# A change to a kernel

A Trainium2 kernel in Tile. Each change is traced through the code before it is run; then its result is given, and at the end why.

## The inputs

From the reference program:

~~~python
kernel_name = 'mk_cond_seq_d4_seqx_r4_e9a80c'
~~~

The reference program's inputs, by name, type and shape:

~~~text
x: float32 [4, 512, 288]
cond_1152: float32 [4, 288]
L0_cond_w_adaln: float32 [288, 1728]
L0_cond_b_adaln: float32 [1728]
L0_cond_w_qkv: float32 [288, 864]
L0_cond_b_qkv: float32 [864]
L0_cond_w_proj: float32 [288, 288]
L0_cond_b_proj: float32 [288]
L0_cond_w_gate: float32 [288, 4]
L0_cond_w1: float32 [4, 288, 1152]
L0_cond_b1: float32 [4, 1152]
L0_cond_w2: float32 [4, 1152, 288]
L0_cond_b2: float32 [4, 288]
L1_cond_W_qkv: float32 [288, 864]
L1_cond_b_qkv: float32 [864]
L1_cond_W_proj: float32 [288, 288]
L1_cond_b_proj: float32 [288]
L1_cond_W_fc1: float32 [288, 1152]
L1_cond_b_fc1: float32 [1152]
L1_cond_W_fc2: float32 [1152, 288]
L1_cond_b_fc2: float32 [288]
L1_cond_W_ada: float32 [288, 1728]
L1_cond_b_ada: float32 [1728]
L2_cond_P: float32 [288, 64]
L2_cond_W: float32 [2016, 288]
L2_cond_b: float32 [2016]
L3_cond_ln1_w: float32 [288]
L3_cond_ln1_b: float32 [288]
L3_cond_wq: float32 [288, 288]
L3_cond_wk: float32 [288, 288]
L3_cond_wv: float32 [288, 288]
L3_cond_wo: float32 [288, 288]
L3_cond_wo_b: float32 [288]
L3_cond_ln2_w: float32 [288]
L3_cond_ln2_b: float32 [288]
L3_cond_fc1_w: float32 [288, 1152]
L3_cond_fc1_b: float32 [1152]
L3_cond_fc2_w: float32 [1152, 288]
L3_cond_fc2_b: float32 [288]
L3_cond_ada_w: float32 [288, 1728]
L3_cond_ada_b: float32 [1728]
~~~

## The kernel

This version passes the check below. Parts that the changes do not touch are left out, as marked.

~~~python
from contextlib import ExitStack
import concourse.bass as bass
import concourse.tile as tile
from concourse import mybir
from concourse.masks import make_identity
from concourse._compat import with_exitstack
F32 = mybir.dt.float32
I32 = mybir.dt.int32
AF = mybir.ActivationFunctionType
ALU = mybir.AluOpType
AX = mybir.AxisListType
PSUM = bass.MemoryType.PSUM
B, T, C = 4, 512, 288
P = 128
NT = T // P
KC, CP = 3, 96
MC, RR = 2, 32
CR = (MC + 1) * P
H, D, DP = 16, 18, 32
NG, GH = 4, 4
HC = P // D
OR = 64
FF = 1152
NF = FF // P
FW = 3
E = 4
HB = B // 2
HT = HB * NT
SW = 256
NS = 2 * HB * T // SW + E - 1
# ... lines 31 to 36 stand in the diff
NTAYLOR = 8
WR = 256
TINY = 1e-37
@with_exitstack
def kernel_body(ctx: ExitStack, tc: tile.TileContext, a: dict, out: bass.AP):
    nc = tc.nc
    cst = ctx.enter_context(tc.tile_pool(name="cst", bufs=1))
    wt = ctx.enter_context(tc.tile_pool(name="wt", bufs=1))
    stream = ctx.enter_context(tc.tile_pool(name="stream", bufs=3))
    bgp = ctx.enter_context(tc.tile_pool(name="bgp", bufs=2))
    small = ctx.enter_context(tc.tile_pool(name="small", bufs=4))
    act = ctx.enter_context(tc.tile_pool(name="act", bufs=2))
    psum = ctx.enter_context(tc.tile_pool(name="psum", bufs=1, space=PSUM))
    banks = {"sc": 4, "de": 3}
    def bank(tag, name):
        return psum.tile([P, 512], F32, tag=tag, name=name, bufs=banks[tag])
    def misc(name):
        return bank("de", name)
    last = [None]
    def mm(*args, **kwargs):
        ins = nc.tensor.matmul(*args, **kwargs).ins
        if last[0] is not None:
            ordered(ins, last[0])
        last[0] = ins
# ... lines 61 to 68 left out
    queues = {nc.sync: "SP", nc.scalar: "ACT"}
    def take(engine, instruction):
        taken[engine] = instruction.ins
    def beside_of(engine, instruction):
        if engine in taken:
            ordered(instruction.ins, taken[engine])
    def in_turn(engine, instruction):
        beside_of(engine, instruction)
        take(engine, instruction)
    ident = cst.tile([P, P], F32, tag="ident", name="ident")
    make_identity(nc, ident)
# ... lines 80 to 83 left out
    earlier = cst.tile([P, E, E], F32, tag="earlier", name="earlier")
# ... lines 85 to 100 left out
    def counted(name, n, step, base=0, along=0):
        whole = act.tile([P, (MC + 1) * FW * P], I32, tag="rt", name=f"{name}i", bufs=1)
        nc.gpsimd.iota(
            whole[:, 0:n], pattern=[[step, n]], base=base, channel_multiplier=along
        )
        t = cst.tile([P, n], F32, tag=name, name=name)
        nc.gpsimd.tensor_copy(t, whole[:, 0:n])
        return t
    lanes = counted("lanes", P, 1)
    tiles = counted("tiles", 2 * NS1 + 1, P)
    slots = counted("slots", NS1, 1)
    fulls = counted("fulls", 2 * HB * T // SW, SW)
    rows3 = counted("rows3", FW, 1, along=FW)
    tokens = counted("tokens", 2 * HT, P, along=1)
    av = psum.tile([P, 512], F32, tag="av", name="av")
    nc.vector.memset(av, 0.0)
    maxima = []
    for n in range(2):
        m = cst.tile([P, NT, NG * DP], F32, tag=f"max{n}", name=f"max{n}")
        nc.gpsimd.memset(m, 0.0)
        maxima.append(m)
    cT = cst.tile([CP, KC, B], F32, tag="cT", name="cT")
    nc.sync.dma_start(cT, a["cT"])
    siluT = cst.tile([CP, KC, RR], F32, tag="siluT", name="siluT")
    nc.gpsimd.memset(siluT, 0.0)
    adab0 = small.tile([CP, 6, KC], F32, tag="short6", name="adab0s", bufs=1)
# ... lines 127 to 136 left out
    def full_chunks(dst, src, queue=nc.sync):
        f = 0
        while f < MC * P:
            n = min(P - f % P, CP - f % CP)
            beside_of(
                queues.get(queue),
                last_transfer(queue,
                    dst[f % P : f % P + n, f // P], src[f % CP : f % CP + n, f // CP]
# ... lines 145 to 147 left out
    def remainder(dst, src, rows, queue=nc.sync):
        for r in rows:
            beside_of(
# ... lines 151 to 156 left out
    def short_rows(dst, src, name, queue, got=None):
# ... lines 158 to 160 left out
        if not early:
            got = small.tile([CP, n, KC], F32, tag=f"short{n}", name=f"{name}s", bufs=1)
# ... lines 163 to 169 left out
    def rows_of(t, c, r, cols):
        rows = slice(0, P) if c < MC else slice(r * RR, (r + 1) * RR)
        return t[rows, c, cols]
    def runs(g):
        got = []
# ... lines 175 to 215 left out
    def matrix(t):
        return t[:, 0 : (MC + 1) * FW * P].rearrange("p (m n) -> p m n", m=MC + 1)
# ... lines 218 to 220 left out
        t = wt.tile([P, W1R], F32, tag="w1", name=f"w1_{l}_{n}", bufs=4)
        features(matrix(t), a[f"w1_{l}"][0, n])
        return t
    def second_weights(l):
        b1 = wt.tile([P, NF], F32, tag="b1", name=f"b1_{l}", bufs=2)
        w2 = []
        def part(n):
            f = slice(n * FW, (n + 1) * FW)
            w2.append(wt.tile([P, W2R], F32, tag="w2", name=f"w2_{l}_{n}", bufs=FW))
            to = w2[n][:, 0 : FW * C].rearrange("p (f c) -> p f c", c=C)
# ... lines 231 to 233 left out
        return b1, w2, [lambda n=n: part(n) for n in range(NF // FW)]
# ... lines 235 to 239 left out
    dram = ctx.enter_context(tc.tile_pool(name="dram", bufs=1, space=bass.MemoryType.DRAM))
    by_rows = [(0, 1)]
    gates, shifts, scales = {}, {}, {}
    def modulation(l):
        queue = nc.gpsimd
        bias = wt.tile([P, MC + 1, 6], F32, tag="adab", name=f"adab{l}", bufs=2)
        mod = wt.tile([P, 4, MC + 1, B], F32, tag="mod", name=f"mod{l}", bufs=2)
        gate = wt.tile([B, 2, C], F32, tag="gate", name=f"gate{l}", bufs=2)
        for i in range(2):
            gates[l, i] = dram.tile([B, C], F32, tag=f"gate{l}_{i}", name=f"gates{l}_{i}")
            if (l, i) in by_rows:
                for kept, n in ((shifts, "shift"), (scales, "scale")):
                    kept[l, i] = dram.tile([B, C], F32, tag=f"{n}{l}_{i}", name=f"{n}s{l}_{i}")
        def half(i):
            pieces, whole = [], l > 0 or i > 0
# ... lines 255 to 295 left out
            if (l, i) in by_rows:
                for q, kept in ((1, shifts[l, i]), (2, scales[l, i])):
                    r = slice(q * RR, q * RR + B)
                    for k in range(KC):
                        row = a[f"adab{l}"][:, 3 * i + q - 1, k : k + 1].rearrange("p k -> k p")
                        to = rows[r, k * CP : (k + 1) * CP]
# ... lines 302 to 327 left out
            sh, sc = mod[:, 2 * i, :, :], mod[:, 2 * i + 1, :, :]
# ... lines 329 to 345 left out
    def transposed(src, dst, name, evacuate, n=P):
        for kc in range(KC):
            yield T // 2
            ps = misc(f"{name}_{kc}")
            for t in range(NT):
                mm(
# ... lines 352 to 354 left out
                    is_transpose=True,
# ... lines 356 to 359 left out
    def moments(name, b, eps):
# ... lines 361 to 364 left out
        def step(t):
            beside_of("DVE", nc.vector.bn_stats(st[:, t, :], x[:, b * NT + t, :]))
            nc.vector.bn_aggr(mv[:, t, :], st[:, t, :])
            if t == NT - 1:
                nc.vector.tensor_scalar_add(ve, mv[:, :, 1], eps)
                ins = nc.gpsimd.tensor_tensor(rstd, ve, mhalf, ALU.pow)
# ... lines 371 to 373 left out
    def standardized(l, i, b, eps):
# ... lines 375 to 377 left out
        def scaled(t):
            def one(o, i):
# ... lines 380 to 393 left out
    def laid(xn, hT, l, i, b, mod):
        def evacuate(o, ps, kc):
            take(
                "ACT",
                nc.scalar.activation(
# ... lines 399 to 401 left out
                    bias=mod[:, 2 * i, kc, b : b + 1],
# ... lines 403 to 407 left out
        return pool.tile([P, MC + 1, T], F32, tag="hT", name=name)
# ... lines 409 to 412 left out
        row = gates[l, i][b : b + 1, :]
# ... lines 414 to 447 left out
        w, _ = dots(k, m[0:n, k:C], v[0:n, 0 : C - k], n)
# ... lines 449 to 453 left out
    def reflections():
# ... lines 455 to 464 left out
        ps = bank("de", "psback")
        nc.tensor.matmul(ps[0:RK, 0:C], lhsT=back, rhs=pT[:, 0:C], start=True, stop=True)
        nc.vector.tensor_copy(pT[:, 0:C], ps[0:RK, 0:C])
        for k in range(RK):
            n = RK - k
            def one(name):
# ... lines 471 to 474 left out
            rest, ins = dots(k, tail, tail, n)
# ... lines 476 to 492 left out
    def subspace():
        nc.gpsimd.memset(uT[0:RK], 0.0)
        nc.gpsimd.tensor_copy(uT[0:RK, 0:RK], ident[0:RK, 0:RK])
        kept = dram.tile([RK, C + 2], F32, tag="kept", name="kept")
# ... lines 497 to 514 left out
    def exponential():
        flat = dram.tile([B, RK * RK], F32, tag="flat", name="flat")
        parts, side = RK * RK // WR, 3
        bias = bgp.tile([side * RR, WR], F32, tag="rbias", name="rbias", bufs=1)
        nc.gpsimd.memset(bias, 0.0)
        for first in range(0, parts, side):
            ns = range(first, min(first + side, parts))
            pieces = []
            for q, n in enumerate(ns):
# ... lines 524 to 526 left out
                to = bias[q * RR : q * RR + B]
# ... lines 528 to 567 left out
        ps = turned_round("psup", up)
# ... lines 569 to 586 left out
        ps = turned_round("psm", m)
# ... lines 588 to 619 left out
    inside = [False]
    def tick(both=False):
# ... lines 622 to 624 left out
    def attention(l, w, mod, eps, feed, ticks, hT=None, then=None, also=()):
        name = f"a{l}"
        groups = [(b, g) for b in range(B) for g in range(NG)]
        inside[0] = True
        with ExitStack() as es:
            pool = es.enter_context(tc.tile_pool(name=name, bufs=2))
            hTs, xns, vs, qks, raws, outs, gbs = {}, {}, {}, {}, {}, {}, {}
# ... lines 632 to 738 left out
            def shift(r):
                ps = misc(f"{name}sh{r}")
                m = maxima[r % 2]
                for t in range(NT):
                    mm(
# ... lines 744 to 746 left out
                        is_transpose=True,
# ... lines 748 to 762 left out
            def collect(r):
                b, g = groups[r]
                raw = raws.pop(r)
                if g == 0:
                    for n in ("o", "r"):
                        outs[b, n] = pool.tile(
# ... lines 769 to 781 left out
            def invert(r):
# ... lines 783 to 785 left out
                one = pool.tile([GH, T], F32, tag="one", name=f"{name}one{r}", bufs=1)
# ... lines 787 to 834 left out
            def others(r):
                jobs, steps = {}, [[] for _ in range(2 * NT)]
# ... lines 837 to 867 left out
                if g == 0 and b > 1:
                    jobs["X"] = project(b - 2, 1)
                if r >= feed.loads_from and (r + 1) % feed.loads_every == 0:
                    for k in feed.loads_at:
                        if loads:
                            steps[k].append(loads.pop(0))
                for when, k, step in also:
                    if when == r:
                        steps[k].append(step)
                if r == n - 1:
                    while loads:
                        steps[6].append(loads.pop(0))
                    spaced(feed.begin())
                return jobs, feed.beside(r, jobs, pieces, spaced), steps
            def work_off(jobs, pieces):
                for one in pieces:
                    if one in jobs:
                        next(jobs[one], None)
            def places_of_first():
                for f in range(NF):
                    q = f * feed.width % T
                    if q == 0:
                        n = f * feed.width // T
                        tag = f"qk{n % 2}" if n < 4 else "p"
                        t = pool.tile([P, T], F32, tag=tag, name=f"{name}f{f}", bufs=tags[tag])
                    yield t[:, q : q + feed.width]
# ... lines 894 to 896 left out
            if hT is None:
                xns[0] = at_once(standardized(l, 0, 0, eps))
                first.insert(0, activations(0))
            else:
                hTs[0] = hT
# ... lines 902 to 904 left out
            def started(jobs):
                for kind, job in jobs.items():
                    if kind != "R":
                        next(job)
            jobs, _, steps = others(0)
            jobs["X"], jobs["Y"] = values(0, 0), values(0, 2)
            started(jobs)
            for t, pieces in enumerate(("QQQQ", "QQQQQ", "XXXXX", "YYYYY")):
# ... lines 913 to 915 left out
                work_off(jobs, pieces)
# ... lines 917 to 919 left out
            for r in range(1, n):
                jobs, pieces, steps = others(r)
                started(jobs)
                if r == NG and then is not None:
                    beside.insert(0, then)
                for k in range(gaps):
# ... lines 926 to 934 left out
                    work_off(jobs, pieces.get(k, ""))
                    if k == gaps - 1:
                        for kind, job in jobs.items():
# ... lines 938 to 940 left out
                    some = ticks if r < feed.sorts_from else ticks // 2
                    if k % 2 and (k + 3) % (gaps // some) == 0:
                        tick()
            jobs, _, steps = others(n)
            jobs["A"] = feed.activations()
            started(jobs)
            for k in range(NT + 1):
# ... lines 948 to 951 left out
                work_off(jobs, feed.last_pieces[k])
# ... lines 953 to 959 left out
            inside[0] = False
            hidden = feed.first(places_of_first())
            next(hidden)
            sums(n - 1, 2)
            sums(n - 1, 3)
            drain(hidden)
# ... lines 966 to 969 left out
            rest = feed.third()
            for _ in range(feed.ahead):
                next(rest)
            for t in range(NT // 2):
                drain(project(B - 1, t))
            drain(rest)
    def drain(work):
        for _ in work:
            pass
    def add_gated(y, g, tt, name):
        t = act.tile([P, C], F32, tag="gated", name=name, bufs=3)
        nc.vector.tensor_mul(t, y, g)
# ... lines 982 to 988 stand in the diff
        ahead = 3 * NF
        def __init__(self, name, items):
            self.name, self.items = name, items
            self.hms, self.its, self.streamed = {}, {}, 0
            self.alone = True
        def loads(self, l):
            w1, second = [], []
            self.weights = w1, second
            def first(n):
                w1.append(matrix(first_weights(l, n)))
            def rest(n):
                if n == 0:
                    b1, w2, parts = second_weights(l)
                    second.extend([b1, w2])
                    self.parts = parts
                self.parts[n]()
            parts = range(NF // FW)
            return [lambda n=n: first(n) for n in parts] + [lambda n=n: rest(n) for n in parts]
        def beside(self, r, jobs, pieces, spaced):
            return pieces
        def went(self, columns):
            self.streamed += 0 if self.alone else columns
# ... lines 1011 to 1048 stand in the diff
                ps = bank("de", f"{self.name}o{i}_{t}")
                for f in range(NF):
                    mm(
                        ps[:, 0:C],
                        lhsT=hm[f][:, t * P : (t + 1) * P],
                        rhs=w2(f),
                        start=(f == 0),
                        stop=(f == NF - 1),
                    )
                    self.went(C)
                    if f == NF - 1:
                        self.contract(i, t, ps[:, 0:C])
                    yield
        def first(self, places):
            self.its[0] = self.ready(0)
            self.places = places
            self.hms[0] = [next(places) for _ in range(4)]
            yield from self.hidden([(0, f) for f in range(4)])
        def second(self):
            self.hms[0] += list(self.places)
            yield from self.hidden([(0, f) for f in range(4, 8)])
            yield from self.hidden([(0, 8)])
        def third(self):
            yield from self.contraction(0)
        def breathe(self):
            pass
        def others(self, pool):
            chunks = [(i, f) for i in range(1, self.items) for f in range(NF)]
            tiles = self.width // P
            jobs = []
            self.alone = False
            def run(n):
                while jobs and n > 0:
                    next(jobs[0][1])
                    self.breathe()
                    jobs[0][2] -= 1
# ... lines 1085 to 1104 stand in the diff
    class Dense(Feed):
        pace = 1000
        def __init__(self, l, mod, eps, func, store):
            super().__init__(f"f{l}", B)
            self.l, self.mod = l, mod
            self.eps, self.func, self.store = eps, func, store
            self.b2 = wt.tile([P, C], F32, tag="b2", name=f"{self.name}b2", bufs=2)
            nc.sync.dma_start(self.b2, a[f"b2_{l}"].partition_broadcast(P))
            self.hTs, self.gbs = {}, {}
# ... lines 1114 to 1116 left out
        def activations(self, b=0):
            self.hTs[b] = turned(f"{self.name}hT{b}")
            yield from laid(self.xn, self.hTs[b], self.l, 1, b, self.mod)
        def ready(self, b):
            self.gbs[b] = gate_of(self.l, 1, b)
            w1, (b1, w2) = self.weights
            def bias(f):
                return b1[:, f : f + 1]
            return self.hTs.pop(b), w1, bias, lambda f: row_of(w2, f), self.func
        def event(self, b, f):
            if b + 1 < B and f == 2:
                for step in self.begin(b + 1):
                    step()
            if b + 1 < B and f == 5:
                yield from self.activations(b + 1)
# ... lines 1132 to 1134 left out
            take("DVE", nc.vector.tensor_add(y, ps, self.b2))
            nc.vector.tensor_mul(y, y, self.gbs[b])
            nc.gpsimd.tensor_add(x[:, tt, :], x[:, tt, :], y)
            if self.store:
                nc.sync.dma_start(out[b, t * P : (t + 1) * P, :], x[:, tt, :])
        def finish(self):
            with ExitStack() as es:
# ... lines 1142 to 1148 stand in the diff
        ahead = 14
# ... lines 1150 to 1164 stand in the diff
                return [wt.tile([P] + shape, dtype, tag=f"{tag}{h}", name=f"{tag}{h}") for h in (0, 1)]
            self.rank, self.cw = pair("rank", [HT, E]), pair("cw", [HT, E])
            self.place, self.two = pair("place", [2, HT], I32), pair("two", [2, HT])
            self.wrow, self.token = pair("wrow", [NS1, FW], I32), pair("token", [2 * NS1], I32)
            self.erow = pair("erow", [NS1], I32)
            self.left = wt.tile([P, 5, E], F32, tag="left", name="left")
            self.starts = wt.tile([P, 2 * E + 1], F32, tag="starts", name="starts")
            self.listed = wt.tile([P, 2 * NS], F32, tag="listed", name="listed")
            self.routing = self.sorting()
        def loads(self, l):
            w1c = self.w1c.rearrange("(e p n) c -> e p n c", e=E, n=FW)
            got = [lambda: features(self.wg[:, :, 0:E], a["wgate"])]
            def copied(dst, src):
                got.append(lambda: nc.sync.dma_start(dst, src))
            for e in range(E):
                w1 = a[f"w1_{l}"][e].rearrange("n q k c -> q n k c")
                f = 0
                while f < MC * P:
                    n = min(P - f % P, CP - f % CP)
# ... lines 1184 to 1194 stand in the diff
        def modulated(self, b):
# ... lines 1196 to 1202 stand in the diff
                    t = (self.pool or act).tile(
                        [P, C],
                        F32,
                        tag="mrow" if self.pool else "gated",
                        name=f"{name}{n}",
                        bufs=2 if self.pool else 3,
                    )
                    row = kept[self.l, 1][b : b + 1, :]
                    beside_of("SP", nc.sync.dma_start(t, row.partition_broadcast(P)))
                    rows[n] = t
            def scaled(t):
                o, i = xm[:, t, 0:C], x[:, b * NT + t, :]
                beside_of(
                    "DVE",
                    nc.vector.scalar_tensor_tensor(
                        o, i, mv[:, t, 0:1], rows["sc"], ALU.subtract, ALU.mult
                    ),
                )
# ... lines 1221 to 1232 stand in the diff
        def ranked(self, b):
            name = f"{self.name}r{b}"
            xm, h = self.xb, b // HB
            turn = self.scratch(f"{name}T")
            whole = turn[:, 0 : MC * T].rearrange("p (m t) -> p m t", m=MC)
            rest = turn[:, MC * T : MC * T + P]
            for c in range(MC):
                ps = misc(f"{name}t{c}")
                for t in range(NT):
                    mm(
                        ps[:, t * P : (t + 1) * P],
                        lhsT=xm[:, t, c * P : (c + 1) * P],
                        rhs=ident,
                        is_transpose=True,
# ... lines 1247 to 1249 left out
                take("ACT", nc.scalar.copy(whole[:, c, :], ps))
                yield
            ps = misc(f"{name}t{MC}")
            for t in range(NT):
                mm(
                    ps[t * RR : (t + 1) * RR, 0:P],
                    lhsT=xm[:, t, MC * P : C],
                    rhs=ident,
# ... lines 1258 to 1260 left out
            take("ACT", nc.scalar.copy(rest, ps[:, 0:P]))
            yield
            ps = misc(f"{name}l")
            for c in range(MC + 1):
                for t in range(NT):
                    mm(
                        ps[t * RR : (t + 1) * RR, 0:P],
                        lhsT=rows_of(self.wg, c, t, slice(0, RR)),
                        rhs=whole[:, c, t * P : (t + 1) * P]
                        if c < MC
                        else rest[t * RR : (t + 1) * RR, :],
# ... lines 1272 to 1278 left out
            mm(ps[:, 0:P], lhsT=lT, rhs=ident, is_transpose=True, start=True, stop=True)
            lg = small.tile([P, NT, E], F32, tag="lg", name=f"{name}lg", bufs=2)
            nc.vector.tensor_copy(lg, ps[:, 0:P].rearrange("p (t e) -> p t e", e=RR)[:, :, 0:E])
            q = slice(b % HB * NT, (b % HB + 1) * NT)
            yield from choose(name, lg, self.rank[h][:, q, :], self.cw[h][:, q, :])
        def placed(self, h):
# ... lines 1285 to 1297 left out
            mm(ps[:, 0 : n + E], lhsT=ones, rhs=flat, start=True, stop=False)
            sels = sel.rearrange("p t e -> p (t e)")
            mm(ps[:, 0:n], lhsT=upper, rhs=sels, start=False, stop=True)
# ... lines 1301 to 1306 left out
            def slots_of(o, v, n):
                over = t3("over", [E, 2 * HB * T // SW])[:, :, 0:n]
                shape = [P, E, n]
                nc.vector.tensor_tensor(
                    over,
                    v.unsqueeze(2).to_broadcast(shape),
                    fulls[:, 0:n].unsqueeze(1).to_broadcast(shape),
# ... lines 1314 to 1316 left out
            def before(o, v):
                prior = t3("prior", [E, E])
                nc.vector.tensor_mul(prior, earlier, v.unsqueeze(1).to_broadcast(wide4))
# ... lines 1320 to 1323 left out
            if h == 0:
                taken, a_ = t3("taken", [E]), t3("a", [E])
                nc.vector.tensor_scalar_add(left, count, 1.0 - SW)
                slots_of(used, left, HB * T // SW)
# ... lines 1328 to 1330 left out
                nc.vector.scalar_tensor_tensor(left, taken, -float(SW), count, ALU.mult, ALU.add)
                slots_of(g, left, HB * T // SW)
                before(starts[:, 0:E], g)
                nc.vector.tensor_scalar(
                    a_, at, float(NF0), float(SW), ALU.min, ALU.mult
                )
                nc.vector.tensor_scalar_mul(b, taken, float(SW))
                nc.vector.tensor_scalar(
                    d, starts[:, 0:E], float(NF0), float(SW), ALU.add, ALU.mult
# ... lines 1340 to 1343 left out
            else:
# ... lines 1345 to 1349 left out
                nc.vector.tensor_add(
                    starts[:, E : 2 * E], at, self.starts[:, 2 * E :].to_broadcast([P, E])
# ... lines 1352 to 1354 left out
            def each(v):
                return v.unsqueeze(1).to_broadcast([P, HT, E])
# ... lines 1357 to 1372 left out
            nc.vector.tensor_tensor(
                past,
                slots[:, 0:ns].unsqueeze(2).to_broadcast([P, ns, nf]),
                firsts[:, 1 : nf + 1].unsqueeze(1).to_broadcast([P, ns, nf]),
# ... lines 1377 to 1384 left out
            nc.vector.scalar_tensor_tensor(
                self.wrow[h][:, 0:ns, :],
                e.unsqueeze(2).to_broadcast([P, ns, FW]),
                float(P * FW),
                rows3.unsqueeze(1).to_broadcast([P, ns, FW]),
# ... lines 1390 to 1392 left out
            if h == 0:
                nc.vector.scalar_tensor_tensor(
                    la, starts[:, 0:E], float(SW), left, ALU.mult, ALU.add
                )
                nc.vector.scalar_tensor_tensor(lb, g, float(SW), left, ALU.mult, ALU.subtract)
# ... lines 1398 to 1400 left out
                nc.vector.tensor_sub(lk, total.to_broadcast([P, E]), lk)
                nc.vector.tensor_scalar_mul(lk, lk, float(SW))
            yield
            wide = act.tile([P, NT, CR], F32, tag="xn", name=f"{name}w", bufs=1)
# ... lines 1405 to 1408 left out
            inside = wide[:, n * (m + 1) : n * (2 * m + 1)].rearrange("p (n m) -> p n m", n=n)
            flat = two.rearrange("p j t -> p (j t)")
            nc.vector.tensor_tensor(
                past,
                flat.unsqueeze(2).to_broadcast([P, n, m + 1]),
                tiles[:, 0 : m + 1].unsqueeze(1).to_broadcast([P, n, m + 1]),
# ... lines 1415 to 1419 left out
            nc.vector.tensor_sub(inside, past[:, :, 0:m], past[:, :, 1 : m + 1])
            for j in range(2):
                o = inside[:, j * HT : (j + 1) * HT, :]
                own = tokens[:, h * HT : (h + 1) * HT]
                nc.vector.tensor_mul(o, o, own.unsqueeze(2).to_broadcast([P, HT, m]))
            def lanes_of(k):
                hot = self.scratch(f"{name}h{k}")[:, 0 : HT * P]
                hot = hot.rearrange("p (t m) -> p t m", t=HT)
                nc.vector.tensor_tensor(
                    hot,
                    lane[:, k * HT : (k + 1) * HT].unsqueeze(2).to_broadcast([P, HT, P]),
                    lanes.unsqueeze(1).to_broadcast([P, HT, P]),
# ... lines 1432 to 1435 left out
            if h == 0:
                for n in range(FW):
                    self.first_part(0, n)
                self.first_part(1, 0)
                for n in range(FW):
# ... lines 1441 to 1443 left out
            for k in range(2):
                for t in range(HT):
                    mm(
                        ps[:, 0:m],
                        lhsT=hot[:, t, :],
                        rhs=inside[:, k * HT + t, :],
# ... lines 1450 to 1456 left out
            if h == 0:
                take("DVE", nc.vector.tensor_copy(self.listed, ps[:, 0:m]))
                nc.vector.tensor_copy(self.token[0][:, 0 : 2 * NF0], self.listed[:, 0 : 2 * NF0])
            else:
                rest = self.listed[:, 2 * NF0 :]
                take("DVE", nc.vector.tensor_add(self.token[1][:, 0:k], ps[:, 0:k], rest))
                nc.vector.tensor_copy(self.token[1][:, k:], ps[:, k:m])
# ... lines 1464 to 1470 stand in the diff
            for b in range(HB):
                yield from self.ranked(b)
            yield from self.placed(0)
        def beside(self, r, jobs, pieces, spaced):
            if r == 10:
                loaded, steps = self.modulated(0)
                loaded()
# ... lines 1478 to 1489 left out
            if more:
                jobs["R"] = self.routing
# ... lines 1492 to 1498 left out
                    dst, None, table, bass.IndirectOffsetOnAxis(row, 0)
                ),
            )
        def slot(self, i):
            return (0, i) if i < NF0 else (1, i - NF0)
        def first_part(self, i, n):
# ... lines 1505 to 1512 stand in the diff
        def second_part(self, i, n):
            pool = self.pool if i % 2 else wt
            t = pool.tile([P, W2R], F32, tag="w2", name=f"{self.name}w2_{i}_{n}", bufs=FW)
            h, s = self.slot(i)
            self.gathered(t, self.w2c, self.wrow[h][:, s, n : n + 1])
            self.w2s.setdefault(i, []).append(t)
            if n == 0:
                b2 = self.b2s[i] = wt.tile([P, C], F32, tag="b2", name=f"{self.name}b2_{i}", bufs=2)
# ... lines 1521 to 1527 stand in the diff
                k = s * SW // P + t
                self.gathered(xs[:, t, :], self.xm[h], self.token[h][:, k : k + 1])
            return [lambda t=t: one(t) for t in range(SW // P)]
        def activations(self, i=0):
            xs = self.xss.pop(i)
            hT = self.hTs[i] = turned(f"{self.name}hT{i}")
            for c in range(MC + 1):
                yield
# ... lines 1536 to 1565 stand in the diff
            take("DVE", nc.vector.tensor_add(y, y, self.b2s[i]))
            for h, n in ((0, 0), (1, NF0)):
                row = (i - n) * SW + t * P
                if 0 <= row < (NS, NS1)[h] * SW:
                    take("SP", nc.sync.dma_start(self.eo[h][row : row + P, :], y))
            if t == SW // P - 1:
                self.w2s.pop(i)
                self.b2s.pop(i)
        def fetched(self, h, t):
# ... lines 1575 to 1580 left out
            if t % NT == 0:
                self.gb[t // NT] = gate_of(self.l, 1, h * HB + t // NT)
        def combined(self, h, t):
            tt = h * HT + t
            y, c, g = self.ys[:, t % 2], self.two[h][:, :, t : t + 1], self.gb[t // NT]
            def weighted(j):
                ins = nc.vector.scalar_tensor_tensor(
# ... lines 1588 to 1602 left out
        def event(self, i, f):
            for step in self.plan.pop((i, f), ()):
                step()
            return
            yield
        def finish(self, l, mod, eps, loads):
            def at(i, f, *steps):
                self.plan.setdefault((i, f), []).extend(steps)
            def piece():
                next(self.routing)
            def second_half():
                for b in range(HB, B):
                    yield from self.ranked(b)
                yield from self.placed(1)
            def combining(h, t):
                steps = []
                first = lambda: (steps.extend(self.combined(h, t)), steps[0]())
# ... lines 1620 to 1627 left out
            for n, load in enumerate(loads):
                at(NS // 2 + n, 4, load)
            def gather(i):
                self.gathers = []
                if i + 1 in (2, NF0):
                    self.gathers += self.tokens_of(i + 1)
                for n in range(FW):
                    if i < last:
                        self.gathers.append(lambda n=n: self.first_part(i + 1, n))
                    self.gathers.append(lambda n=n: self.second_part(i, n))
                self.urgent = len(self.gathers) - 1
                if i + 2 <= last and i + 2 != NF0:
                    two = []
                    self.gathers += [
                        lambda: (two.extend(self.tokens_of(i + 2)), two[0]()),
# ... lines 1643 to 1645 left out
            def gathered(left):
                while len(self.gathers) > left():
# ... lines 1648 to 1654 left out
            rest = {}
            def rows_of_batch(b):
                loaded, rest[b] = self.modulated(b)
                loaded()
            def two_of(b):
                for step in rest[b][0:2]:
                    step()
                rest[b] = rest[b][2:]
            def placed():
                while self.fine:
# ... lines 1665 to 1668 left out
            b0, b1 = (lambda: two_of(HB)), (lambda: two_of(HB + 1))
            self.fine = [
                b0, b0, b0, b0, lambda: None,
                piece, piece, lambda: both(piece, lambda: rows_of_batch(HB + 1)),
                piece, lambda: both(b1, piece), lambda: both(b1, piece),
                b1, b1, lambda: None,
# ... lines 1675 to 1769 left out
    for _ in range(2):
# ... lines 1771 to 1779 left out
    hT, also = feed.finish(1, mod, 1e-6, loads)
# ... lines 1781 to 1795 left out
    hT = turned("a3hT0")
    drain(laid(xn, hT, 3, 0, 0, mod))
# ... lines 1798 to 1808 left out
def _layout(i):
# ... lines 1810 to 1828 left out
    def mlp(l, w1, b1, w2, b2):
        w1 = w1.reshape(-1, KC, CP, NF // FW, FW * P).transpose(0, 3, 2, 1, 4)
# ... lines 1831 to 1882 left out
~~~

## The check

Each version is built for the chip and then run in the instruction-level simulator with its race detector on. The run must end, and the outputs must be finite and agree with the reference within bounds. A version can fail by a data race, a semaphore race, a deadlock, NaN or inf, wrong values, a read of memory that it has not written, or a refusal by the build. The simulator fills memory that was never written with NaN and refuses most reads of bytes that still belong to an earlier tile. Tile gives a tile its slot at its first write; tiles of one tag take their slots in the order in which the code first writes them, while other ready work may be reordered; a deadlock over slots is found when the kernel is built. The race detector takes semaphore waits and drains, with what follows from them, as order. Queue order serves between TensorE's matmuls and transposes, except in the row-tile case below; on another engine it does not order a compute instruction's write after an earlier compute instruction's read, whatever the distance. It also counts as data races, when nothing orders them, two engines on one PSUM bank and 32-partition quadrant, reads included; two matmuls from different row tiles of one tiling mode into one bank and quadrant; and two Pool instructions in which different Q7 cores both read or both write the same 16 partitions, the cores being counted from each operand's start partition. A wait on an engine's compute instruction covers its earlier compute instructions. Most reads of SBUF or PSUM bytes last written under another tensor's name are refused, padding included.

## Change 1, to the kernel above

~~~diff
--- before.py
+++ after.py
@@ -31,6 +31,7 @@
 NF0 = 2 * HB * T // SW - (E - 1)
 NS1 = 2 * B * T // SW + E - 1 - NF0
 W1R = (MC + 1) * FW * P + FW
+W1E = (MC * FW + 1) * P + FW
 W2R = FW * C
 RK = 64
 NSQ = 16
@@ -982,7 +983,7 @@
         nc.gpsimd.tensor_add(x[:, tt, :], x[:, tt, :], t)
     class Feed:
         pace, both = 1200, False
-        width = T
+        width, together = T, GH
         loads_from, loads_every, loads_at = 3, 2, (6,)
         sorts_from = B * NG
         last_pieces = ("AAAA", "XXX", "XX", "", "")
@@ -1011,38 +1012,59 @@
             if self.streamed >= self.pace:
                 self.streamed -= self.pace
                 tick(self.both)
+        def rest(self, i, f, r):
+            w1 = self.its[i][1]
+            return rows_of(w1[f // FW], MC, r, slice(f % FW * P, (f % FW + 1) * P))
         def hidden(self, chunks):
-            ps = [bank("sc", f"{self.name}h{i}_{f}") for i, f in chunks]
+            whole = [bank("sc", f"{self.name}h{i}_{f}") for i, f in chunks[0:GH]]
+            ps = []
+            for r in range(len(chunks)):
+                q = r // GH * self.width
+                if r < 2 * GH:
+                    ps.append(whole[r % GH][:, q : q + self.width])
+                else:
+                    ps.append(av[:, 0 : self.width])
             for r, (i, f) in enumerate(chunks):
+                mm(
+                    ps[r],
+                    lhsT=self.rest(i, f, r % GH),
+                    rhs=rows_of(self.its[i][0], MC, r % GH, slice(0, self.width)),
+                    start=(r < GH or r == 2 * GH),
+                    stop=False,
+                )
+            yield
+            for q in range(min(GH, len(chunks))):
+                pair = list(range(q, min(len(chunks), 2 * GH), GH))
+                yield from self.columns(chunks, ps, pair)
+            if len(chunks) > 2 * GH:
+                yield from self.columns(chunks, ps, [2 * GH])
+            if self.together < NF:
+                for i, f in chunks:
+                    yield from self.event(i, f)
+        def columns(self, chunks, ps, some):
+            for r in some:
+                i, f = chunks[r]
                 hT, w1 = self.its[i][0:2]
-                mm(
-                    ps[r][:, 0 : self.width],
-                    lhsT=rows_of(w1[f // FW], MC, r, slice(f % FW * P, (f % FW + 1) * P)),
-                    rhs=rows_of(hT, MC, r, slice(0, self.width)),
-                    start=True,
-                    stop=False,
-                )
-            yield
-            for r, (i, f) in enumerate(chunks):
-                hT, w1, b1, _, func = self.its[i]
                 for c in range(MC):
                     mm(
-                        ps[r][:, 0 : self.width],
+                        ps[r],
                         lhsT=w1[f // FW][:, c, f % FW * P : (f % FW + 1) * P],
                         rhs=hT[:, c, 0 : self.width],
                         start=False,
-                        stop=(c == MC - 1),
+                        stop=(c == MC - 1 and r == some[-1]),
                     )
                     self.went(self.width)
                     yield
+            for r in some:
+                i, f = chunks[r]
+                b1, _, func = self.its[i][2:5]
                 take(
                     "ACT",
-                    nc.scalar.activation(
-                        self.hms[i][f], ps[r][:, 0 : self.width], func, bias=b1(f)
-                    ),
-                )
-            for i, f in chunks:
-                yield from self.event(i, f)
+                    nc.scalar.activation(self.hms[i][f], ps[r], func, bias=b1(f)),
+                )
+            if self.together == NF:
+                for r in some:
+                    yield from self.event(*chunks[r])
         def contraction(self, i):
             hm, w2 = self.hms.pop(i), self.its.pop(i)[3]
             for t in range(self.width // P):
@@ -1085,20 +1107,24 @@
                     n -= 1
                     if jobs[0][2] == 0:
                         jobs.pop(0)
-            for k in range(0, len(chunks), 4):
-                for i, f in chunks[k : k + 4]:
+            for k in range(0, len(chunks), self.together):
+                group = chunks[k : k + self.together]
+                for i, f in group:
                     if f == 0:
                         while jobs and jobs[0][0] <= i - 2:
                             run(1)
                         self.its[i] = self.ready(i)
                         hm = pool.tile([P, NF, self.width], F32, tag="hm", name=f"{self.name}hm{i}")
                         self.hms[i] = [hm[:, n, :] for n in range(NF)]
-                for _ in self.hidden(chunks[k : k + 4]):
+                for _ in self.hidden(group):
                     self.breathe()
-                for i, f in chunks[k : k + 4]:
+                for i, f in group:
                     if f == NF - 1:
                         jobs.append([i, self.contraction(i), tiles * NF])
-                if jobs:
+                if self.together == NF:
+                    while jobs and jobs[0][0] < group[0][0]:
+                        run(1)
+                elif jobs:
                     left = max(1, NF * (jobs[0][0] + 1) // 4 - k // 4)
                     run(-(-jobs[0][2] // left))
             run(len(chunks) * tiles)
@@ -1142,7 +1168,7 @@
                 self.others(es.enter_context(tc.tile_pool(name=self.name, bufs=2)))
     class Experts(Feed):
         pace, both = 1500, True
-        width = SW
+        width, together = SW, NF
         loads_from, loads_every, loads_at = 2, 1, (0, 2, 4, 6)
         sorts_from = 10
         last_pieces = ("XXX", "XX", "", "AAA", "")
@@ -1150,15 +1176,15 @@
         def __init__(self, l, eps):
             super().__init__(f"e{l}", NF0 + NS1)
             self.l, self.eps = l, eps
-            self.w1s, self.w2s, self.b2s, self.xss, self.hTs = {}, {}, {}, {}, {}
+            self.w1s, self.w2s, self.b2s, self.xss, self.hTs, self.rests = {}, {}, {}, {}, {}, {}
             self.wg = wt.tile([P, MC + 1, RR], F32, tag="wg", name="wg")
             nc.gpsimd.memset(self.wg, 0.0)
             self.pool, self.plan, self.gb = None, {}, {}
             def kept(tag, shape):
                 return dram.tile(shape, F32, tag=tag, name=tag)
-            self.w1c = kept("w1c", [E * P * FW, W1R])
+            self.w1c = kept("w1c", [E * P * FW, W1E])
             self.w2c = a[f"w2_{l}"].rearrange("e p (n f) c -> (e p n) (f c)", f=FW)
-            self.xm = [kept(f"xm{h}", [(h + 1) * HB * T, C]) for h in range(2)]
+            self.xm = [kept(f"xm{h}", [(h + 1) * HB * T, CR]) for h in range(2)]
             self.eo = [kept(f"eo{h}", [n * SW, C]) for h, n in enumerate((NS, NS1))]
             self.fine, self.gathers, self.since = [], [], 0
             def pair(tag, shape, dtype=F32):
@@ -1184,11 +1210,16 @@
                     c = slice(f // P * FW * P, (f // P + 1) * FW * P)
                     copied(w1c[e, f % P : f % P + n, :, c], w1[f % CP : f % CP + n, :, f // CP, :])
                     f += n
-                for r in range(P // RR):
-                    c = slice(MC * FW * P, (MC + 1) * FW * P)
-                    copied(w1c[e, r * RR : (r + 1) * RR, :, c], w1[CP - RR : CP, :, KC - 1, :])
+                def rests(r, w1=w1, e=e):
+                    for n in range(FW):
+                        j = (r - n * FW) % GH % FW
+                        nc.sync.dma_start(
+                            w1c[e, r * RR : (r + 1) * RR, n, MC * FW * P : W1E - FW],
+                            w1[CP - RR : CP, n, KC - 1, j * P : (j + 1) * P],
+                        )
+                got.extend([lambda r=r, rests=rests: rests(r) for r in range(GH)])
                 copied(
-                    w1c[e, :, :, (MC + 1) * FW * P :],
+                    w1c[e, :, :, W1E - FW :],
                     a[f"b1_{l}"][e].rearrange("p (n c) -> p n c", n=FW),
                 )
             return got
@@ -1196,7 +1227,7 @@
             name = f"{self.name}m{b}"
             mv, rstd, steps = moments(name, b, self.eps)
             xm = act.tile([P, NT, CR], F32, tag="xn", name=name, bufs=1)
-            self.xb = xm[:, :, 0:C]
+            self.xb = xm
             rows = {}
             def loaded():
                 for n, kept in (("sh", shifts), ("sc", scales)):
@@ -1221,12 +1252,16 @@
                 nc.vector.scalar_tensor_tensor(
                     o, o, rstd[:, t : t + 1], rows["sh"], ALU.mult, ALU.add
                 )
+                nc.vector.tensor_copy(
+                    xm[:, t, C:CR].rearrange("p (r f) -> p r f", f=RR),
+                    xm[:, t, MC * P : C].unsqueeze(1).to_broadcast([P, P // RR - 1, RR]),
+                )
                 if t == NT - 1:
                     h, q = b // HB, slice(b % HB * T, (b % HB + 1) * T)
                     for k in range(h, 2):
                         r = slice(h * HB * T + q.start, h * HB * T + q.stop)
                         to = self.xm[k][r, :].rearrange("(t p) c -> p t c", p=P)
-                        beside_of("SP", nc.sync.dma_start(to, xm[:, :, 0:C]))
+                        beside_of("SP", nc.sync.dma_start(to, xm))
             return loaded, steps + [lambda t=t: scaled(t) for t in range(NT)]
         def scratch(self, name):
             return act.tile([P, (MC + 1) * FW * P], F32, tag="rt", name=name, bufs=1)
@@ -1464,7 +1499,7 @@
             if h == 0:
                 xs = act.tile([P, NT, CR], F32, tag="xn", name=f"{self.name}x01", bufs=1)
                 for i in range(2):
-                    for one in self.tokens_of(i, xs[:, 2 * i : 2 * i + 2, 0:C]):
+                    for one in self.tokens_of(i, xs[:, 2 * i : 2 * i + 2, :]):
                         one()
             yield
         def sorting(self):
@@ -1505,8 +1540,12 @@
             inside = i == 0 or i % 2 == 1 or n == 0
             pool = wt if inside else self.pool
             t = pool.tile(
-                [P, W1R], F32, tag="w1", name=f"{self.name}w1_{i}_{n}", bufs=4 if inside else 2
-            )
+                [P, W1R if inside else W1E],
+                F32,
+                tag="w1",
+                name=f"{self.name}w1_{i}_{n}",
+                bufs=4 if inside else 2,
+            )[:, 0:W1E]
             h, s = self.slot(i)
             self.gathered(t, self.w1c, self.wrow[h][:, s, n : n + 1])
             self.w1s.setdefault(i, []).append(t)
@@ -1521,7 +1560,7 @@
                 self.gathered(b2, a[f"b2_{self.l}"], self.erow[h][:, s : s + 1])
         def tokens_of(self, i, xs=None):
             if xs is None:
-                xs = self.pool.tile([P, SW // P, C], F32, tag="xs", name=f"{self.name}xs{i}")
+                xs = self.pool.tile([P, SW // P, CR], F32, tag="xs", name=f"{self.name}xs{i}")
             h, s = self.slot(i)
             self.xss[i] = xs
             def one(t):
@@ -1536,30 +1575,30 @@
                 ps = misc(f"{self.name}xt{i}_{c}")
                 for t in range(SW // P):
                     q = slice(t * P, (t + 1) * P)
-                    outs = [(slice(0, P), slice(c * P, (c + 1) * P))]
-                    if c == MC:
-                        outs = [
-                            (slice(r * RR, (r + 1) * RR), slice(MC * P, C)) for r in range(P // RR)
-                        ]
-                    for o, f in outs:
-                        mm(
-                            ps[o, q],
-                            lhsT=xs[:, t, f],
-                            rhs=ident,
-                            is_transpose=c < MC,
-                            start=True,
-                            stop=True,
-                        )
+                    f = slice(c * P, (c + 1) * P)
+                    mm(
+                        ps[:, q],
+                        lhsT=xs[:, t, f],
+                        rhs=ident,
+                        is_transpose=True,
+                        start=True,
+                        stop=True,
+                    )
                 take("ACT", nc.scalar.copy(hT[:, c, 0:SW], ps[:, 0:SW]))
         def begin(self, b=0):
             return []
         def ready(self, i):
             w1, w2 = self.w1s.pop(i), self.w2s.setdefault(i, [])
             def bias(f):
-                n = (MC + 1) * FW * P + f % FW
+                n = W1E - FW + f % FW
                 return w1[f // FW][:, n : n + 1]
-            parts = [matrix(t) for t in w1]
+            parts = [
+                t[:, 0 : MC * FW * P].rearrange("p (m n) -> p m n", m=MC) for t in w1
+            ]
+            self.rests[i] = w1
             return self.hTs.pop(i), parts, bias, lambda f: row_of(w2, f), AF.Gelu_apprx_tanh
+        def rest(self, i, f, r):
+            return self.rests[i][f // FW][r * RR : (r + 1) * RR, MC * FW * P : W1E - FW]
         def contract(self, i, t, ps):
             y = act.tile([P, C], F32, tag="gated", name=f"{self.name}r{i}_{t}", bufs=3)
             take("ACT", nc.scalar.copy(y, ps))
~~~

### Trace

**Step 1. Hunks in order.**
- W1E = (2·3+1)·128+3 = 899 is added.
- Feed gains `together`, which is GH=4 for Feed and NF=9 for Experts.
- `hidden` and `columns`: up to nine chunks in the four "sc" banks plus `av`; start/stop flags and event order change.
- `others`: the group size becomes `together`, and contraction i-1 runs whole after hidden i.
- Experts: `w1c` is 899 wide, `xm` is CR=384 wide, and `rests` is added.
- `loads`: the rest weights go in as one 128-column block per row group.
- `modulated`: `xb` is the whole tile, a DVE copy fills columns 288:384, and the DMA moves the full width.
- `placed`, `first_part`, `tokens_of`, `activations`, `ready`: widths follow, and c=2 becomes a full transpose.

**Step 2. Does each row group hold the right weights?** `j = (r - n * FW) % GH % FW` places block j of part n in row group r. The read is `rest(i, f, r % GH)`.
- f=0: n=0, group 0, j=0.
- f=4: n=1, group 0, (0-3)%4=1, and f%3=1.
- f=5: n=1, group 1, (1-3)%4=2, and f%3=2.
- f=8: n=2, group 0, (0-6)%4=2, and f%3=2.

In `others`, chunks start at item 1 and groups are nine long, so r=f. `first` has r=f=0..3. `second` has f=4..7 at r=0..3, with f%4=r, and then f=8 at r=0. Every case matches. A group that no chunk uses gets j=3%3=0, a harmless filler.

**Step 3. Is `w1c` fully written before the gather of 899 columns?** The MC loop writes columns 0:384 and 384:768 on 128 rows for every n. `rests` writes 768:896 for r=0..3 and n=0..2, as [32,128] from `w1[64:96, n, 2, ...]`. The last copy writes 896:899. The default arguments bind `w1`, `e`, `r` and `rests`, so late binding does no harm. The list keeps four `rests` entries per expert. Bias column `W1E - FW + f % FW` is 896..898. Covered.

**Step 4. The wide `xm`.** `scaled` writes 0:288, then `tensor_copy` writes 288:384 as [P,3,32] from 256:288 broadcast; source and destination are disjoint, both SBUF on VectorE. The copy reads what the previous DVE instruction wrote. The Trainium skill says a DRAIN alone does not make that safe, but Tile tracks the dependency and inserts the wait. The DMA `to` is [P,4,384], as is `xm`. `xs` receives 384-wide rows in both of its forms. The `ranked` slices still stop at C.

**Step 5. Transposes.** With c=2, `xs[:, t, 256:384]` is four copies of 32 features, so the output on partitions 32r..32r+31 is the rest for row group r. This is the layout that `rows_of(hT, MC, r, ...)` reads. fp32 in and out, 128×128, column ranges 0:128 and 128:256 of one bank; the second `start=True` clears bits, not data. Correct.

**Step 6. PSUM flags with nine chunks.** Bank q: chunk q starts with `start=True`, K=32, all 128 output partitions, columns 0:256. Chunk q+4 then writes columns 256:512 with `start=False`. The Trainium skill's PSUM page says a first matmul clears the whole 2 KiB bank on the written quadrants, and a later one overwrites where the bit is clear. So chunk q+4 overwrites, and the MC matmuls of both add. Nothing else starts in that bank until both activations are done. Chunk 8 has `r == 2 * GH`, hence its own start in `av`. The stop falls on the last chunk of each pair, before either read.

**Step 7. Do row tiles collide?** Bank q receives row tile q twice (r=q, r=q+4), as `r % GH` gives. `av` receives row tile 0 only. The K=128 matmuls are another tiling mode. Closed by `whole[r % GH]` paired with `rest(i, f, r % GH)`.

**Step 8. Do ScalarE and TensorE meet in a bank?** `columns` issues all four matmuls of a pair, and then both activations. A pair's bank is next written through a new "sc" tile, which waits for release. `av` is one tile reused each item: the next item's r=8 rest matmul waits for the ACT read by Tile's tracking. That read depends only on earlier matmuls, so no cycle arises.

**Step 9. Can `av` be in other use?** `hidden` touches it only with more than eight chunks, thus only in Experts' `others`, called from `finish` after the attention of layer 1. Later attention finds finite values where the one `memset(av, 0.0)` left zeros. If it relied on zero rather than finite data in rows it does not write, values would suffer. The attention lines that write and read `av` are left out. The same tile is reused for sixteen rounds per attention after a single memset, which needs a start per round; a need for exact zeros in unwritten rows cannot be read off.

**Step 10. Space.** In the finish pool, `xs` grows by 2·96·4=768 bytes per slot, 1536 over two. `w1` shrinks by 256·4=1024 per slot, 2048 over two. The net is a decrease. `wt` keeps W1R.

**Step 11. Slots under the new order.** Item 1: hidden(1) is traced, then `jobs[0][0] < group[0][0]` is 1<1, so nothing runs. Item 2: hidden(2), then contraction(1), 18 steps. Item 3 reuses the `hm` slot of 1, whose readers are already traced. `w2` has three slots per parity, so part 3 needs contraction(1) done, which holds. `w1` in `wt`: from item 1 on, even items take one and odd items three, total four; `first_part(i+1)` needs hidden(i-1), traced. `b2` has two slots and follows contraction i-2. At item 18, `run(len(chunks) * tiles)` drains the last 18 steps. No cycle.

**Step 12. Do the planned events still fall right?** Within an item they now run 0,4,1,5,2,6,3,7,8, and before contraction i-1. `eo[0]` is last written by contraction(10). Formerly left reached 1 at k=92, so it finished before the events of (11,6). Now it is traced after hidden(11), so a fetch of `eo[0]` planned at item 11 would read too early, whereas one from item 12 on is in order. The `at(...)` lines for fetching, gathering and activations are left out. The printed `at(NS // 2 + n, 4, load)` does not depend on that order.

**Step 13. Dense.** `together` is 4, events still come after the group, r<4, q=0 and `ps` is a full bank. The `elif jobs` branch is the old rule. Values and flags are as before.

**Step 14. Weighing.** No printed line yields a fault. The riskiest new access is the `start=False` write into the upper half of each "sc" bank, closed by the bank-wide clear from `start=(r < GH or ...)`. The remaining doubt is the unseen plan in `finish` and the attention's use of `av`. The forecast is a pass, with wrong or unwritten `eo` reads as the main alternative.

Verdict before the run: it passes the check (chance of passing: 72 in 100).

### Result

The version passed the check.

## Why change 1 passed

A near version failed with a data race:

~~~text
PsumBankConflict: PSUM bank conflict (core 0): PE WRITE(e0h1_0_4305) and the earlier PE WRITE(e0h1_0_4305) both use PSUM bank 7, partitions 0-31, and nothing orders them: the earlier instruction is PE instruction #1287 and engine PE is only synchronized with PE instructions through #1286. PSUM collision: two Tensor Engine matmuls from different row tiles (stationary operands at SBUF partitions 0 and 32, tiling mode 32x128) write the same PSUM bank quadrant (partitions 0-127 and 0-127) without ordering. The PE array runs different row tiles of one tiling mode concurrently; on trn2 this is NRT error 1004 (PSUM_COLLISION) at 4 or more fp32 columns per matmul and silently wrong sums at 1-2 colum [cut]
~~~

From that version to this one (the hunks that bear on the fault; 2 others are left out):

~~~diff
--- before.py
+++ after.py
@@ -1017,13 +1017,12 @@
             return rows_of(w1[f // FW], MC, r, slice(f % FW * P, (f % FW + 1) * P))
         def hidden(self, chunks):
-            n = min(len(chunks), GH)
-            whole = [bank("sc", f"{self.name}h{i}_{f}") for i, f in chunks[0:n]]
-            if len(chunks) > n:
-                whole.append(av)
-                n += 1
+            whole = [bank("sc", f"{self.name}h{i}_{f}") for i, f in chunks[0:GH]]
             ps = []
             for r in range(len(chunks)):
-                q = r // n * self.width
-                ps.append(whole[r % n][:, q : q + self.width])
+                q = r // GH * self.width
+                if r < 2 * GH:
+                    ps.append(whole[r % GH][:, q : q + self.width])
+                else:
+                    ps.append(av[:, 0 : self.width])
             for r, (i, f) in enumerate(chunks):
                 mm(
@@ -1031,10 +1030,20 @@
                     lhsT=self.rest(i, f, r % GH),
                     rhs=rows_of(self.its[i][0], MC, r % GH, slice(0, self.width)),
-                    start=(r < n),
+                    start=(r < GH or r == 2 * GH),
                     stop=False,
                 )
             yield
-            for r, (i, f) in enumerate(chunks):
-                hT, w1, b1, _, func = self.its[i]
+            for q in range(min(GH, len(chunks))):
+                pair = list(range(q, min(len(chunks), 2 * GH), GH))
+                yield from self.columns(chunks, ps, pair)
+            if len(chunks) > 2 * GH:
+                yield from self.columns(chunks, ps, [2 * GH])
+            if self.together < NF:
+                for i, f in chunks:
+                    yield from self.event(i, f)
+        def columns(self, chunks, ps, some):
+            for r in some:
+                i, f = chunks[r]
+                hT, w1 = self.its[i][0:2]
                 for c in range(MC):
                     mm(
~~~

The easiest place to break is the first pass of `hidden` over nine chunks. Its K=32 rest matmuls come from row tiles `r % GH` and share PSUM banks. The Trainium skill's PSUM page says different row tiles may not access one bank at the same time, and the message applies that rule.

The near version put `av` into `whole`, so `n` was 5, and used `whole[r % n]` with `self.rest(i, f, r % GH)`. Chunk 5 then landed in the bank of chunk 0, but from row tile 5 % 4 = 1. Chunks 6 and 7 shared banks 1 and 2 of the list in the same way, from row tiles 2 and 3 against 1 and 2. The message names `e0h1_0`, the bank of item 1, chunk 0, with stationary operands at partitions 0 and 32. That pair is likely chunk 0 and chunk 5.

Here `whole[r % GH]` uses the same modulus as the row tile. Chunks q and q+4 share bank and row tile, so queue order serves. Chunk 8 goes alone to `av`. `start=(r < GH or r == 2 * GH)` clears each bank once. `rests` lays block `j = (r - n * FW) % GH % FW` at the partitions that `rest` reads, so the values hold too.

On a chip. No chip run of this version is shown, and a pass in the simulator leaves that open.

The trace in hindsight. The forecast was right. Step 7 decided it, by pairing `whole[r % GH]` with `rest(i, f, r % GH)`, and step 6 settled the flags.

Step 9 is false in "called from `finish` after the attention of layer 1": the message's name `e0h1_0`, with `super().__init__(f"e{l}", ...)`, makes these the experts of layer 0. The printed `feed.finish(1, ...)` returns `hT, also`, which `attention` takes as parameters, so layer 1's attention likely follows.

The recounts in steps 10 to 12 hold (2048 bytes against 1536, 19 items, k=92). Steps 9, 11 and 12 leaned on left-out lines. The pass settles, for the simulator, that later use of `av` and the planned `eo` reads survive the new order.

To carry over. When more K=32 matmul groups are packed into the same quadrants of shared PSUM banks, check that the bank index and the row-tile index go by the same modulus, so that no bank quadrant gets two row tiles of one tiling mode with nothing ordering them, and that each bank quadrant is cleared by one start only while its groups are open.
